# A change to a kernel

A Trainium2 kernel in Tile for eight cores. Each change is traced through the code before it is run; then its result is given, and at the end why.

## The inputs

From the reference program:

~~~python
kernel_name = 'mk_cond_resid_d2_seqx_r2_f672d7'
_drawn_inputs = setup_float32
def setup_float32(seed: int=0):
    np.random.seed(seed)
    _w = jnp.asarray
    def _rec_inputs():
        import jax
        import jax.numpy as jnp
        _rk = jax.random.key(0)
        x = -0.000125 + 0.9999 * jax.random.normal(jax.random.fold_in(_rk, 1), (16, 512, 512), jnp.float32)
        _lenS = 512 - jax.random.randint(jax.random.fold_in(_rk, 7), (16,), 0, max(1, 512 // 4) + 1, jnp.int32)
        _lenS2 = 512 - jax.random.randint(jax.random.fold_in(_rk, 8), (16,), 0, max(1, 512 // 4) + 1, jnp.int32)
        cond_1024 = -0.00493535 + 1.00056 * jax.random.normal(jax.random.fold_in(_rk, 11), (16, 512), jnp.float32)
        return (x, cond_1024)
    x, cond_1024 = _rec_inputs()
    def _L0_cond_setup():
        import jax, jax.numpy as jnp
        import numpy as np
        import math
        N, T, D, H = (64, 256, 512, 512)
        key = jax.random.key(0)
        k1, k2, k3, k4 = jax.random.split(key, 4)
        x = jax.random.normal(k1, (N, T, D), dtype=jnp.float32)
        h0 = jax.random.normal(k2, (N, H), dtype=jnp.float32)
        Wx = jax.random.normal(k3, (D, 4 * H), dtype=jnp.float32) / math.sqrt(D)
        Wh = jax.random.normal(k4, (H, 4 * H), dtype=jnp.float32) / math.sqrt(H)
        b = jnp.zeros((4 * H,), dtype=jnp.float32)
        return {'x': x, 'h0': h0, 'Wx': Wx, 'Wh': Wh, 'b': b}
    _L0_cond_all = _L0_cond_setup()
    _L0_cond_in = {k: v for k, v in _L0_cond_all.items() if k in ('Wx', 'Wh', 'b')}
    del _L0_cond_all
    def _L1_cond_setup():
        import jax, jax.numpy as jnp
        import numpy as np
        N, T, D, H = (128, 256, 512, 512)
        key = jax.random.key(0)
        k1, k2, k3, k4 = jax.random.split(key, 4)
        x = jax.random.normal(k1, (N, T, D), dtype=jnp.float32)
        h0 = jax.random.normal(k2, (N, H), dtype=jnp.float32)
        Wx = jax.random.normal(k3, (D, H), dtype=jnp.float32) / np.sqrt(D)
        Wh = jax.random.normal(k4, (H, H), dtype=jnp.float32) / np.sqrt(H)
        b = jnp.zeros((H,), dtype=jnp.float32)
        return {'x': x, 'h0': h0, 'Wx': Wx, 'Wh': Wh, 'b': b}
    _L1_cond_all = _L1_cond_setup()
    _L1_cond_in = {k: v for k, v in _L1_cond_all.items() if k in ('Wx', 'Wh', 'b')}
    del _L1_cond_all
    return {'x': x, 'cond_1024': cond_1024, 'L0_cond_Wx': _L0_cond_in['Wx'], 'L0_cond_Wh': _L0_cond_in['Wh'], 'L0_cond_b': _L0_cond_in['b'], 'L1_cond_Wx': _L1_cond_in['Wx'], 'L1_cond_Wh': _L1_cond_in['Wh'], 'L1_cond_b': _L1_cond_in['b']}
def setup_float32(seed=0):
    import zlib
    import numpy as np
    out = dict(_drawn_inputs(seed))
    spreads = {'L0_cond_b': (0.0, 0.1), 'L1_cond_b': (0.0, 0.1)}
    factors = {}
    for name, (base, spread) in spreads.items():
        noise = np.random.default_rng([zlib.crc32(name.encode()), seed]).standard_normal(out[name].shape)
        drawn = base * np.exp(spread * noise) if base else spread * noise
        out[name] = jnp.asarray(drawn.astype(out[name].dtype))
    for name, factor in factors.items():
        out[name] = (out[name] * factor).astype(out[name].dtype)
    return out
def setup_inputs():
    return {k: jnp.asarray(v).astype(jnp.bfloat16) for k, v in setup_float32(0).items()}
~~~

## The kernel

This version passes the check below.

~~~python
import concourse.bass as bass
import concourse.tile as tile
from concourse import mybir
from concourse.kernels.custom_comms.operand import get_peer_info
from concourse.libnrt import ArmIdentity
from concourse.masks import make_identity
AF = mybir.ActivationFunctionType
ALU = mybir.AluOpType
BF = mybir.dt.bfloat16
F32 = mybir.dt.float32
NB = 4
T = 512
XB = 32
NXB = T // XB
GROUPS = [32] * 14 + [16] * 3 + [8, 4, 4]
START = [sum(GROUPS[:i]) for i in range(len(GROUPS))]
NG = len(GROUPS)
PIECES = [(n,) for n in GROUPS[:-1]] + [(2, 1, 1)]
TAIL = sum(n <= 8 for n in GROUPS)
PB = [(0, 8), (8, 32)] + [(i * XB, (i + 1) * XB) for i in range(1, NXB)]
NPB = len(PB)
XCHUNKS = [(1, 4), (4, 8), (8, 12), (12, 16)]
ORDER = [
    ("g", 0, 0, 0), ("g", 0, 2, 0), ("f", 0, 0, 0), ("B", 0, 2, 0), ("g", 0, 1, 0), ("f", 0, 2, 0), ("B", 0, 1, 0),
    ("f", 0, 1, 0), ("f", 2, 0, 0), ("g", 2, 0, 0), ("f", 2, 1, 0), ("g", 2, 1, 0), ("g", 2, 2, 0), ("g", 1, 0, 0),
    ("B", 0, 3, 0), ("f", 2, 2, 0), ("f", 1, 2, 0), ("f", 1, 0, 0), ("f", 3, 0, 0), ("f", 3, 2, 0), ("g", 3, 0, 0),
    ("f", 2, 3, 0), ("f", 1, 3, 0), ("g", 3, 2, 0), ("f", 3, 1, 0), ("g", 1, 2, 0), ("f", 1, 1, 0), ("f", 3, 3, 0),
    ("g", 3, 1, 0), ("f", 0, 3, 0), ("g", 1, 1, 0), ("o", 2, 0, 0), ("o", 1, 0, 0), ("o", 3, 0, 0), ("o", 0, 0, 0),
    ("g", 2, 3, 0), ("g", 0, 3, 0), ("o", 2, 2, 0), ("g", 3, 3, 0), ("g", 1, 3, 0), ("o", 1, 2, 0), ("o", 0, 2, 0),
    ("o", 3, 2, 0), ("A", 0, 2, 1), ("o", 2, 3, 0), ("A", 0, 1, 1), ("o", 2, 1, 0), ("o", 1, 1, 0), ("A", 0, 0, 1),
    ("o", 0, 1, 0), ("o", 3, 1, 0), ("o", 3, 3, 0), ("o", 0, 3, 0), ("o", 1, 3, 0), ("A", 0, 3, 1), ("B", 0, 0, 1),
]
ACT_ORDER = [
    ("Ao", 3, -1), ("T", 3, -1), ("Af", 0, 0), ("Af", 2, 0), ("Ag", 0, 0), ("Ag", 2, 0), ("Af", 1, 0),
    ("Af", 3, 0), ("Ag", 1, 0), ("Ao", 0, 0), ("T", 0, 0), ("T", 2, 0), ("Ag", 3, 0), ("Ao", 2, 0),
    ("T", 1, 0), ("Ao", 1, 0),
]
DVE_ORDER = [
    ("H", 1, -1), ("H", 3, -1), ("M", 0, 0), ("M", 2, 0), ("S", 0, 0), ("S", 2, 0), ("M", 1, 0),
    ("M", 3, 0), ("S", 1, 0), ("H", 0, 0), ("S", 3, 0), ("H", 2, 0),
]
SLOT = {"g": 0, "i": 1, "f": 2, "o": 3}
RG = 4
COL = {"i": 0, "f": 512, "o": 1024, "g": 1536}
ARMS = 128
def input_shard_spec():
    return {
        "x": (("core_b", "hbm"), None, None),
        "cond_1024": (("core_b", "hbm"), None),
    }
class Streams:
    def __init__(self, tc, tag, engines):
        self.engines = engines
        self.sem = {e: tc.alloc_semaphore(f"{tag}_{e}") for e in engines}
        self.sems = list(self.sem.values())
        self.total = {}
        self.by = {}
        self.pos = {}
        self.ops = {e: [] for e in engines}
    def add(self, e, key, waits, fn, signal=True, sem=None, n=None):
        op = {"waits": waits, "fn": fn, "sem": None, "know": None}
        if signal:
            s = sem or self.sem[e]
            self.total[s] = self.total.get(s, 0) + 1
            self.by.setdefault(s, []).append(op)
            self.pos[key] = (s, n or self.total[s])
            op["sem"] = s
            op["n"] = n or self.total[s]
        self.ops[e].append(op)
    def reduce(self):
        at = {e: 0 for e in self.engines}
        know = {e: {} for e in self.engines}
        fired = {}
        makers = {}
        for s, ops in self.by.items():
            for op in ops:
                makers.setdefault((s, op["n"]), []).append(op)
        moved = True
        while moved:
            moved = False
            for e in self.engines:
                while at[e] < len(self.ops[e]):
                    op = self.ops[e][at[e]]
                    need = {}
                    for key in op["waits"]:
                        s, n = key[1:] if key[0] == "ext" else self.pos.get(key, (None, 0))
                        if n > 0:
                            need[s] = max(n, need.get(s, 0))
                    if any(s in self.total and fired.get(s, 0) < n for s, n in need.items()):
                        break
                    k = know[e]
                    new = {s: n for s, n in need.items() if n > k.get(s, 0)}
                    told = {}
                    for s, n in new.items():
                        for m in makers.get((s, n), []):
                            for s2, n2 in m["know"].items():
                                if s2 != s:
                                    told[s2] = max(n2, told.get(s2, 0))
                    op["need"] = [(s, n) for s, n in new.items() if told.get(s, 0) < n]
                    for s, n in list(new.items()) + list(told.items()):
                        k[s] = max(n, k.get(s, 0))
                    op["know"] = dict(k)
                    if op["sem"] is not None:
                        fired[op["sem"]] = fired.get(op["sem"], 0) + 1
                    at[e] += 1
                    moved = True
        assert all(at[e] == len(self.ops[e]) for e in self.engines), "the static orders deadlock"
    def emit(self, e):
        eng = self.engines[e]
        rank = {self.sem[o]: i for i, o in enumerate(("act", "pe", "dve"))}
        rank[self.sem[e]] = -1
        for op in self.ops[e]:
            items = sorted(op["need"], key=lambda it: rank.get(it[0], -2))
            for sem, n in items[:-1]:
                eng.wait_ge(sem, n)
            ins = op["fn"]()
            if items:
                ins.wait_op(items[-1][0], items[-1][1], "sem-ge")
            if op["sem"] is not None:
                ins.then_inc(op["sem"], 1)
def kernel(tc, ins, outs):
    nc = tc.nc
    pe, act, dve, pool, sp = nc.tensor, nc.scalar, nc.vector, nc.gpsimd, nc.sync
    out = outs[0]
    pid = nc.partition_id()
    with tc.sbuf_pool(name="sb", bufs=1) as sb, tc.psum_pool(name="ps", bufs=1) as ps, \
            tc.tile_pool(name="dram", bufs=1, space=bass.MemoryType.DRAM) as dr:
        Wh0 = sb.tile([128, 4, 2048], BF, name="Wh0")
        Wx0 = sb.tile([128, 4, 2048], BF, name="Wx0")
        Wh1 = sb.tile([128, 4, 512], BF, name="Wh1")
        Wx1 = sb.tile([128, 4, 512], BF, name="Wx1")
        ident = sb.tile([128, 128], BF, name="ident")
        ones = sb.tile([128, 128], BF, name="ones")
        b1m = sb.tile([128, 512], BF, name="b1m")
        b0r = sb.tile([16, 128], BF, name="b0r")
        c0r = sb.tile([NB, 512], BF, name="c0r")
        c0T = sb.tile([128, 4, NB], BF, name="c0T")
        xs0 = sb.tile([128, 512], BF, name="xs0")
        xs = sb.tile([128, NXB, 512], BF, name="xs")
        xT = sb.tile([128, NXB, 4, NB, XB], BF, name="xT")
        xW = sb.tile([128, T, 4, 16], BF, name="xW")
        Ht = sb.tile([128, T * 16], BF, name="Ht")
        x1 = [sb.tile([128, 32, 16], BF, name=f"x1_{i}") for i in range(2)]
        h1 = [sb.tile([128, 32, 16], BF, name=f"h1_{i}") for i in range(2)]
        y = [sb.tile([128, 4, NB, 32], BF, name=f"y_{i}") for i in range(2)]
        x1t = [sb.tile([128, 16, n], BF, name=f"x1t{i}") for i, n in enumerate(GROUPS[-TAIL:])]
        h1t = [sb.tile([128, 16, n], BF, name=f"h1t{i}") for i, n in enumerate(GROUPS[-TAIL:])]
        yt = [sb.tile([(4 if g < NG - TAIL else 16) * n, 512], BF, name=f"yt{g}") for g, n in enumerate(GROUPS)]
        gath = [dr.tile([3, 4 * n, 512], BF, name=f"gath{g}") for g, n in enumerate(GROUPS[:NG - TAIL])]
        GI = [[sb.tile([128, 24], F32, name=f"GI{j}{p}") for p in range(2)] for j in range(4)]
        FO = [[sb.tile([128, 2 * NB], F32, name=f"FO{j}{p}") for p in range(2)] for j in range(4)]
        Ct = [[sb.tile([128, 12], F32, name=f"C{j}{p}") for p in range(2)] for j in range(4)]
        Tt = [[sb.tile([128, NB], F32, name=f"T{j}{p}") for p in range(2)] for j in range(4)]
        zero = sb.tile([128, 512], BF, name="zero")
        B = [ps.tile([128, 512], F32, name=f"B{i}") for i in range(8)]
        act.dma_start(out=xs0[:], in_=ins["x"][:, 0:XB, :])
        act.dma_start(out=b0r[:], in_=ins["L0_cond_b"][:].rearrange("(m p) -> m p", p=128))
        act.dma_start(out=c0r[:], in_=ins["cond_1024"][:, :])
        make_identity(nc, ident[:])
        for j in range(4):
            for p in range(2):
                dve.memset(Ct[j][p][:], 0.0)
                dve.memset(GI[j][p][:], 0.0)
                dve.memset(GI[j][p][:].rearrange("p (d b three) -> p d b three", d=2, three=3)[:, 0, :, 1], 1.0)
                dve.memset(GI[j][p][:].rearrange("p (d b three) -> p d b three", d=2, three=3)[:, 1, :, 0], 1.0)
        pool.memset(ones[:], 1.0)
        pool.memset(b1m[:], 0.0)
        pool.memset(zero[:], 0.0)
        for k in range(4):
            pe.matmul(B[4][:, k * 128:(k + 1) * 128], xs0[:, k * 128:(k + 1) * 128], ident[:], start=True, stop=True)
        dve.tensor_copy(xT[:, 0].rearrange("p k b t -> p (k b t)"), B[4][:])
        dve.tensor_scalar_mul(b0r[0:4, :], b0r[0:4, :], 0.5)
        for k in range(4):
            pe.matmul(B[5][:, k * NB:(k + 1) * NB], c0r[:, k * 128:(k + 1) * 128], ident[0:NB, 0:NB], start=True, stop=True)
        dve.tensor_copy(c0T[:], B[5][:, 0:16].rearrange("p (k b) -> p k b", k=4))
        l0 = Streams(tc, "l0", {"pe": pe, "act": act, "dve": dve})
        both = [tc.alloc_semaphore(f"both{j}") for j in range(4)]
        l1 = Streams(tc, "l1", {"pe": pe, "act": act, "dve": dve})
        fin = tc.alloc_semaphore("fin")
        outsem = tc.alloc_semaphore("outsem")
        sent = tc.alloc_semaphore("sent")
        zsem = tc.alloc_semaphore("zsem")
        xsem = [tc.alloc_semaphore(f"xsem{i}") for i in range(len(XCHUNKS))]
        wsem = tc.alloc_semaphore("wsem")
        wxsem = [tc.alloc_semaphore(f"wxsem{i}") for i in range(4)]
        whsem = {g: tc.alloc_semaphore(f"whsem_{g}") for g in "ifog"}
        xwsem = [tc.alloc_semaphore(f"xwsem{i}") for i in range(NPB)]
        hsem = [[tc.alloc_semaphore(f"hsem{g}_{i}") for i in range(len(PIECES[g]))] for g in range(NG)]
        gsem = [tc.alloc_semaphore(f"gsem{g}") for g in range(NG)]
        at = {}
        for k in range(ARMS):
            arm = ArmIdentity(k, n=ARMS)
            at[arm.logical] = arm.pa
        PAIR, GATHER = 8, 16
        def hid(t, k):
            if t < 0:
                return c0T[:, k, :]
            return Ht[:, t * 16 + k * NB:t * 16 + (k + 1) * NB]
        def group(m, t):
            lo = t - (t - m * RG // 8) % RG
            return max(lo, 0), min(lo + RG, T)
        left = {}
        def l0_pe(ty, k, j, t):
            m = j if ty in "gA" else 4 + j
            lo, hi = group(m, t)
            bank = B[m]
            if ty in "AB":
                if t == lo:
                    free = ("Ag", j, t - 1) if ty == "A" else ("Ao", j, t - 1)
                    s0 = 0 if ty == "A" else 2 * NB
                    arrived = [("ext", xwsem[blk], PAIR) for blk, (b0, b1) in enumerate(PB) if b0 < hi and b1 > lo]
                    l0.add("pe", ("A", m, t), [free] + arrived, lambda: pe.matmul(
                        bank[:, 0:(hi - lo) * 2 * NB], ident[:], xW[:, lo:hi, j, s0:s0 + 2 * NB], start=True, stop=False, skip_group_check=True), signal=False)
                return
            free = {"g": ("Ag", j, t - 1), "f": ("Ao", j, t - 1), "o": ("Af", j, t)}[ty]
            left[(ty, j, t)] = left.get((ty, j, t), 0) + 1
            last = left[(ty, j, t)] == 4
            gates = {"g": "gi", "f": "f", "o": "o"}[ty]
            for n, g in enumerate(gates):
                c = COL[g] + j * 128
                d = ((t - lo) * 2 + SLOT[g] % 2) * NB
                fin_mm = last and n == len(gates) - 1
                end = fin_mm and t == hi - 1 and ty != "f"
                loaded = ("scale", k) if g == "i" else ("ext", whsem[g], 16)
                l0.add("pe", ("P" + ty, j, t), [("H", k, t - 1), free, loaded], lambda d=d, c=c, end=end: pe.matmul(
                    bank[:, d:d + NB], Wh0[:, k, c:c + 128], hid(t - 1, k), start=False, stop=end, skip_group_check=True), signal=fin_mm)
        def l0_ew(kind, j, t):
            p, q = t % 2, (t + 1) % 2
            gi = GI[j][p][:]
            by3 = gi.rearrange("p (d b three) -> p d b three", d=2, three=3)
            C3 = Ct[j][p][:].rearrange("p (b three) -> p b three", three=3)[:, :, 2]
            Cp = Ct[j][q][:].rearrange("p (b three) -> p b three", three=3)[:, :, 2]
            F, O, TT = FO[j][p][:, 0:NB], FO[j][p][:, NB:2 * NB], Tt[j][p]
            dg = (t - group(j, t)[0]) * 2 * NB
            df = (t - group(4 + j, t)[0]) * 2 * NB
            if kind == "Ag":
                dst = bass.AP(gi.tensor, gi.offset + 2, [gi.ap[0], [11, 2], [3, NB]])
                l0.add("act", (kind, j, t), [("Pg", j, t)], lambda: act.activation(
                    dst, B[j][:, dg:dg + 2 * NB].rearrange("p (d b) -> p d b", d=2), AF.Tanh), sem=both[j], n=2 * t + 2)
            elif kind == "Af":
                l0.add("act", (kind, j, t), [("Pf", j, t)], lambda: act.activation(F, B[4 + j][:, df:df + NB], AF.Sigmoid))
            elif kind == "Ao":
                l0.add("act", (kind, j, t), [("Po", j, t)], lambda: act.activation(O, B[4 + j][:, df + NB:df + 2 * NB], AF.Sigmoid))
            elif kind == "T":
                l0.add("act", (kind, j, t), [("S", j, t)], lambda: act.activation(TT[:], C3, AF.Tanh, scale=0.5))
            elif kind == "M":
                l0.add("dve", (kind, j, t), [("Af", j, t)], lambda: dve.tensor_tensor(by3[:, 1, :, 2], F, Cp, ALU.mult), sem=both[j], n=2 * t + 2)
            elif kind == "S":
                l0.add("dve", (kind, j, t), [("M", j, t), ("Ag", j, t)], lambda: dve.tensor_tensor_scan(
                    Ct[j][p][:], gi[:, 0:12], gi[:, 12:24], 0.0, ALU.mult, ALU.add))
            elif kind == "H":
                l0.add("dve", (kind, j, t), [("T", j, t), ("Ao", j, t)], lambda: dve.tensor_tensor(hid(t, j), O, TT[:], ALU.mult))
        for k in range(4):
            l0.add("dve", ("scale", k), [("ext", whsem["i"], 16)], lambda k=k: dve.tensor_scalar_mul(
                Wh0[:, k, 0:512], Wh0[:, k, 0:512], 0.5))
        for n in range(-2, T + 2):
            for ty, k, j, off in ORDER:
                if 0 <= n + off < T:
                    l0_pe(ty, k, j, n + off)
            for kind, j, off in ACT_ORDER + DVE_ORDER:
                if 0 <= n + off < T:
                    l0_ew(kind, j, n + off)
        for k in range(4):
            l1.add("dve", ("scale", k), [("ext", wxsem[k], 16)], lambda k=k: dve.tensor_scalar_mul(
                Wx0[:, k, 0:512], Wx0[:, k, 0:512], 0.5))
        def project(blk, j, k, gates):
            lo, hi = PB[blk]
            n = NB * (hi - lo)
            for g in gates:
                loaded = ("scale", k) if g == "i" else ("ext", wxsem[k], 16)
                c, d = COL[g] + j * 128, SLOT[g] * n
                last_mm = k == 3 and g == gates[-1]
                l1.add("pe", ("pp", blk, j), [loaded, ("tc", lo // XB)], lambda c=c, d=d, last_mm=last_mm: pe.matmul(
                    B[j][:, d:d + n], Wx0[:, k, c:c + 128], xT[:, lo // XB, k, :, lo % XB:lo % XB + hi - lo],
                    start=False, stop=last_mm, skip_group_check=True), signal=last_mm)
        def begin(blk, j):
            n = NB * (PB[blk][1] - PB[blk][0])
            sel = ident[0:16, 0:16].rearrange("p (g j) -> p j g", g=4)[:, j]
            for d, gates, m in ((0, 1, 3), (n, 1, 0), (2 * n, 2, 1)):
                l1.add("pe", None, [("ev", blk - 1, j)], lambda d=d, gates=gates, m=m: pe.matmul(
                    B[j][:, d:d + gates * n], b0r[:], sel[:, m:m + gates].unsqueeze(2).to_broadcast([16, gates, n]),
                    start=(d == 0), stop=False, skip_group_check=True), signal=False)
        def evacuate(blk, j):
            lo, hi = PB[blk]
            dst = xW[:, lo:hi, j, :].rearrange("p t c -> p c t")
            src = B[j][:, 0:16 * (hi - lo)].rearrange("p (c t) -> p c t", c=16)
            e, fn = ("act", act.copy) if j % 2 == 0 else ("dve", dve.tensor_copy)
            l1.add(e, ("ev", blk, j), [("pp", blk, j)], lambda: fn(dst, src))
        for blk, (lo, hi) in enumerate(PB):
            xb = lo // XB
            if xb > 0:
                ch = next(i for i, (c0, c1) in enumerate(XCHUNKS) if c0 <= xb < c1)
                bank = B[4 + xb % 2]
                for k in range(4):
                    l1.add("pe", ("tp", xb), [("ext", xsem[ch], 64), ("tc", xb - 2)], lambda bank=bank, k=k, xb=xb: pe.matmul(
                        bank[:, k * 128:(k + 1) * 128], xs[:, xb, k * 128:(k + 1) * 128], ident[:], start=True, stop=True), signal=(k == 3))
                l1.add("dve", ("tc", xb), [("tp", xb)], lambda bank=bank, xb=xb: dve.tensor_copy(
                    xT[:, xb].rearrange("p k b t -> p (k b t)"), bank[:]))
            if blk == 0:
                for j in range(4):
                    begin(blk, j)
                for k in range(4):
                    for j in range(4):
                        project(blk, j, k, "gfoi")
            else:
                for j in range(4):
                    begin(blk, j)
                    for k in range(4):
                        project(blk, j, k, "gfoi")
            for j in range(4):
                evacuate(blk, j)
        R = [B[0], B[1]]
        Y = [B[2], B[3]]
        free_banks = [("ext", wsem, 48), ("ev", NPB - 1, 2), ("ev", NPB - 1, 3)]
        def bias(bank, G, waits):
            for j in range(4):
                l1.add("pe", None, waits, lambda j=j: pe.matmul(
                    bank[:, 0:G * 16].rearrange("p (t c) -> p t c", c=16)[:, :, j * NB:(j + 1) * NB], b1m[:, j * 128:(j + 1) * 128],
                    ones[:, 0:G * NB].rearrange("p (t b) -> p t b", b=NB), start=(j == 0), stop=False, skip_group_check=True), signal=False)
        def inputs(bank, lo, n, src, waits, key):
            for j in range(4):
                for k in range(4):
                    l1.add("pe", key, waits, lambda j=j, k=k: pe.matmul(
                        bank[:, lo * 16:(lo + n) * 16].rearrange("p (t c) -> p t c", c=16)[:, :, j * NB:(j + 1) * NB],
                        Wx1[:, k, j * 128:(j + 1) * 128], src(k), start=False, stop=False, skip_group_check=True),
                        signal=(j == 3 and k == 3))
        def add_x(key, dst, t0, G, waits):
            blk, tb = divmod(t0, XB)
            l1.add("dve", key, waits, lambda: dve.tensor_tensor(
                dst.rearrange("p t (k b) -> p t k b", k=4),
                Ht[:, t0 * 16:(t0 + G) * 16].rearrange("p (t k b) -> p t k b", k=4, b=NB),
                xT[:, blk, :, :, tb:tb + G].rearrange("p k b t -> p t k b"), ALU.add))
        def step(t, bank, c, dst, waits):
            for j in range(4):
                for k in range(4):
                    l1.add("pe", ("r", t), [("h", t - 1)], lambda j=j, k=k: pe.matmul(
                        bank[:, c * 16 + j * NB:c * 16 + (j + 1) * NB], Wh1[:, k, j * 128:(j + 1) * 128],
                        state[t - 1][:, k * NB:(k + 1) * NB], start=False, stop=(j == 3 and k == 3), skip_group_check=True),
                        signal=(j == 3 and k == 3))
            l1.add("act", ("h", t), [("r", t)] + waits, lambda: act.activation(dst, bank[:, c * 16:(c + 1) * 16], AF.Tanh))
            state[t] = dst
        def finish_long(g):
            G, yg, Yb = GROUPS[g], y[g % 2], Y[g % 2]
            xg, hc = x1[g % 2][:, 0:G, :], h1[g % 2][:, 0:G, :]
            l1.add("dve", ("y", g), [("h", START[g] + G - 1), ("tr", g - 2)], lambda: dve.tensor_tensor(
                yg[:].rearrange("p k b t -> p k (b t)")[:, :, 0:NB * G].rearrange("p k (b t) -> p t k b", b=NB),
                xg.rearrange("p t (k b) -> p t k b", k=4),
                hc.rearrange("p t (k b) -> p t k b", k=4), ALU.add))
            for k in range(4):
                l1.add("pe", ("tr", g), [("y", g), ("cp", g - 2)], lambda k=k: pe.matmul(
                    Yb[0:NB * G, k * 128:(k + 1) * 128], yg[:, k].rearrange("p b t -> p (b t)")[:, 0:NB * G], ident[:],
                    start=True, stop=True, skip_group_check=True), signal=(k == 3))
            l1.add("dve", ("cp", g), [("tr", g)], lambda: dve.tensor_copy(yt[g][:], Yb[0:NB * G, :]))
        def finish_short(g):
            G = GROUPS[g]
            for buf, keys, done_ in ((x1t[g - NG], [("x1", g), ("cp", g - 2)], False), (h1t[g - NG], [("h", START[g] + G - 1)], True)):
                for k in range(4):
                    bk = (Y[g % 2], B[4 + g % 2])[k // 2]
                    l1.add("pe", (("tr_lo", g), ("tr", g))[k // 2], keys, lambda k=k, bk=bk, buf=buf, done_=done_: pe.matmul(
                        bk[0:NB * G, k % 2 * 128:(k % 2 + 1) * 128], buf[:, k * NB:(k + 1) * NB, :].rearrange("p b t -> p (b t)"), ident[:],
                        start=(not done_ and k % 2 == 0), stop=done_, skip_group_check=True), signal=(done_ and k % 2 == 1))
            l1.add("dve", ("cp_lo", g), [("tr_lo", g)], lambda: dve.tensor_copy(yt[g][0:NB * G, 0:256], Y[g % 2][0:NB * G, 0:256]))
            e = "act" if g == NG - 1 else "dve"
            l1.add(e, ("cp", g), [("tr", g)], lambda: (act.copy if g == NG - 1 else dve.tensor_copy)(
                yt[g][0:NB * G, 256:512], B[4 + g % 2][0:NB * G, 0:256]))
        state = {-1: c0T[:].rearrange("p k b -> p (k b)")}
        T1 = START[NG - TAIL]
        unfinished, piece = None, 0
        for g, (t0, G) in enumerate(zip(START, GROUPS)):
            if g == NG - TAIL - 1:
                for bank in B[6], B[7]:
                    bias(bank, T - T1, free_banks)
                    blk, tb = divmod(T1, XB)
                    inputs(bank, 0, T - T1, lambda k, blk=blk, tb=tb: xT[:, blk, k, :, tb:tb + T - T1].rearrange("p b t -> p t b"), [], None)
            if g < NG - TAIL:
                bank, xg, hc = R[g % 2], x1[g % 2], h1[g % 2]
                add_x(("x1", g), xg[:, 0:G, :], t0, G, [("ext", hsem[g][0], PAIR), ("pr", g - 2), ("y", g - 2)])
                bias(bank, G, [("h", START[g - 1] - 1 if g > 0 else -1)] + free_banks)
                inputs(bank, 0, G, lambda k, xg=xg, G=G: xg[:, 0:G, k * NB:(k + 1) * NB], [("x1", g)], ("pr", g))
                for tl in range(G):
                    step(t0 + tl, bank, tl, hc[:, tl, :], [("y", g - 2)])
                if g < NG - TAIL - 1:
                    finish_long(g)
                else:
                    unfinished = lambda g=g: finish_long(g)
                continue
            t = t0
            for n, sem in zip(PIECES[g], hsem[g]):
                bank = B[6 + piece % 2]
                piece += 1
                arrived = ("ext", sem, PAIR)
                add_x(("x1", g), x1t[g - NG].rearrange("p c t -> p t c")[:, t - t0:t - t0 + n, :], t, n, [arrived])
                inputs(bank, t - T1, n, lambda k, t=t, n=n: Ht[:, t * 16:(t + n) * 16].rearrange("p (t c) -> p t c", c=16)[:, :, k * NB:(k + 1) * NB],
                       [arrived], None)
                for i in range(n):
                    step(t, bank, t - T1, h1t[g - NG].rearrange("p c t -> p t c")[:, t - t0, :], [])
                    if unfinished:
                        unfinished()
                    unfinished = None
                    t += 1
            unfinished = lambda g=g: finish_short(g)
        unfinished()
        rest = [zero, Wh0, Wx0, Wh1, Wx1, ident, ones, b1m, b0r, c0T, xs, xT, xW, Ht] + x1 + h1 + x1t + h1t + y + B
        for j in range(4):
            for p in range(2):
                rest += [GI[j][p], FO[j][p], Ct[j][p], Tt[j][p]]
        done = {(fin, 5): rest}
        for g in range(NG):
            done[(outsem, g + 1)] = [yt[g]] + gath[g:g + 1]
        l0.reduce()
        l1.reduce()
        with tc.tile_critical(done=done):
            for name, eng in (("pe", pe), ("act", act), ("dve", dve)):
                with eng.If(pid >= 4):
                    l0.emit(name)
                with eng.If(pid < 4):
                    l1.emit(name)
                eng.drain().then_inc(fin, 1)
            Wx_v = ins["L0_cond_Wx"][:, :].rearrange("(k p) c -> p k c", p=128)
            Wh_v = ins["L0_cond_Wh"][:, :].rearrange("(k p) c -> p k c", p=128)
            sp.dma_start(out=Wx0[:, 0, :], in_=Wx_v[:, 0, :]).then_inc(wxsem[0], 16)
            with sp.If(pid >= 4):
                for g in "igfo":
                    sl = slice(COL[g], COL[g] + 512)
                    sp.dma_start(out=Wh0[:, :, sl], in_=Wh_v[:, :, sl]).then_inc(whsem[g], 16)
                for sem in [wxsem[0]] + list(whsem.values()):
                    sp.wait_ge(sem, 16)
            with sp.If(pid < 4):
                for q in range(1, 4):
                    sp.dma_start(out=Wx0[:, q, :], in_=Wx_v[:, q, :]).then_inc(wxsem[q], 16)
                for i, (lo, hi) in enumerate(XCHUNKS):
                    for b in range(NB):
                        sp.dma_start(out=xs[b * XB:(b + 1) * XB, lo:hi, :],
                                     in_=ins["x"][b, lo * XB:hi * XB, :].rearrange("(n t) d -> t n d", t=XB)).then_inc(xsem[i], 16)
                    if i == 0:
                        sp.dma_start(out=Wx1[:], in_=ins["L1_cond_Wx"][:, :].rearrange("(k p) c -> p k c", p=128)).then_inc(wsem, 16)
                        sp.dma_start(out=Wh1[:], in_=ins["L1_cond_Wh"][:, :].rearrange("(k p) c -> p k c", p=128)).then_inc(wsem, 16)
                        sp.dma_start(out=b1m[0:1, :], in_=ins["L1_cond_b"][:].unsqueeze(0)).then_inc(wsem, 16)
                for sem, n in [(q, 16) for q in wxsem] + [(q, 64) for q in xsem] + [(wsem, 48)]:
                    sp.wait_ge(sem, n)
            sp.drain().then_inc(fin, 1)
            for arm in pool.switch_core_id(n=ARMS):
                rank = arm.logical % 8
                chip = arm.logical - rank
                def send(dst, src, sem, to, engines):
                    peer = get_peer_info(arm.pa, at[chip + to])
                    mask = peer.peer_dma_mask
                    assert mask.bit_count() == engines, (arm, to, hex(mask))
                    pool.remote_dma(dst, src, remote_sem=sem, local_sem=sent, pid=peer.peer_pid,
                                    routing_id=peer.peer_routing_id, dma_engine_mask=mask)
                    return engines
                def clear():
                    if rank >= 4:
                        for g in range(NG):
                            pool.memset(yt[g][0:4 * GROUPS[g], :], 0.0)
                    for g in range(NG - TAIL, NG):
                        n = 4 * GROUPS[g]
                        pool.dma_start(out=yt[g][n:4 * n, :], in_=zero[0:3 * n, :]).then_inc(zsem, 16)
                    for g in range(NG - TAIL):
                        pool.dma_start(out=gath[g][:].rearrange("r p d -> p r d"),
                                       in_=zero[0:4 * GROUPS[g], :].unsqueeze(1).to_broadcast([4 * GROUPS[g], 3, 512])).then_inc(zsem, 16)
                    pool.wait_ge(zsem, 16 * NG)
                    pool.drain()
                total = 0
                if rank >= 4:
                    clear()
                    pool.sem_inc(outsem, NG)
                    for g, t0 in enumerate(START):
                        for n, sem in zip(PIECES[g], hsem[g]):
                            pool.wait_ge(l0.sem["dve"], max(l0.pos[("H", k, t0 + n - 1)][1] for k in range(4)))
                            sl = Ht[:, t0 * 16:(t0 + n) * 16]
                            total += send(sl, sl, sem, rank - 4, PAIR)
                            t0 += n
                else:
                    for blk, (lo, hi) in enumerate(PB):
                        pool.wait_ge(l1.sem["act"], l1.pos[("ev", blk, 2)][1])
                        pool.wait_ge(l1.sem["dve"], l1.pos[("ev", blk, 3)][1])
                        sl = xW[:, lo:hi].rearrange("p t j c -> p (t j c)")
                        total += send(sl, sl, xwsem[blk], rank + 4, PAIR)
                    if rank > 0:
                        clear()
                    for g in range(NG):
                        for key in ("cp_lo", g), ("cp", g):
                            if key in l1.pos:
                                pool.wait_ge(*l1.pos[key])
                        if rank == 0:
                            pool.wait_ge(gsem[g], 3 * GATHER)
                        else:
                            n = 4 * GROUPS[g]
                            dst = gath[g][rank - 1] if g < NG - TAIL else yt[g][rank * n:(rank + 1) * n, :]
                            total += send(dst, yt[g][0:n, :], gsem[g], 0, GATHER)
                        pool.sem_inc(outsem, 1)
                if total:
                    pool.wait_ge(sent, total)
            pool.drain().then_inc(fin, 1)
        for g, (t0, G) in enumerate(zip(START, GROUPS)):
            if g < NG - TAIL:
                for b in range(NB):
                    sp.dma_start(out=out[b, t0:t0 + G, :], in_=yt[g][b * G:(b + 1) * G, :])
                sp.dma_start(out=out[4:16, t0:t0 + G, :], in_=gath[g][:].rearrange("r (b t) d -> (r b) t d", b=NB))
            else:
                sp.dma_start(out=out[:, t0:t0 + G, :], in_=yt[g][:])
~~~

## The check

Each version is built for the chip and then run in the instruction-level simulator with its race detector on. The run must end, and the outputs must be finite and agree with the reference within bounds. A version can fail by a data race, a semaphore race, a deadlock, NaN or inf, wrong values, a read of memory that it has not written, or a refusal by the build. The simulator fills memory that was never written with NaN and refuses most reads of bytes that still belong to an earlier tile. Tile gives a tile its slot at its first write; tiles of one tag take their slots in the order in which the code first writes them, while other ready work may be reordered; a deadlock over slots is found when the kernel is built. The race detector takes semaphore waits and drains, with what follows from them, as order. Queue order serves between TensorE's matmuls and transposes, except in the row-tile case below; on another engine it does not order a compute instruction's write after an earlier compute instruction's read, whatever the distance. It also counts as data races, when nothing orders them, two engines on one PSUM bank and 32-partition quadrant, reads included; two matmuls from different row tiles of one tiling mode into one bank and quadrant; and two Pool instructions in which different Q7 cores both read or both write the same 16 partitions, the cores being counted from each operand's start partition. A wait on an engine's compute instruction covers its earlier compute instructions. Most reads of SBUF or PSUM bytes last written under another tensor's name are refused, padding included.

## Change 1, to the kernel above

~~~diff
--- before.py
+++ after.py
@@ -17,7 +17,7 @@
 NG = len(GROUPS)
 PIECES = [(n,) for n in GROUPS[:-1]] + [(2, 1, 1)]
 TAIL = sum(n <= 8 for n in GROUPS)
-PB = [(0, 8), (8, 32)] + [(i * XB, (i + 1) * XB) for i in range(1, NXB)]
+PB = [(0, 6), (6, 16), (16, 32)] + [(i * XB, (i + 1) * XB) for i in range(1, NXB)]
 NPB = len(PB)
 XCHUNKS = [(1, 4), (4, 8), (8, 12), (12, 16)]
 ORDER = [
@@ -134,6 +134,7 @@
         b1m = sb.tile([128, 512], BF, name="b1m")
         b0r = sb.tile([16, 128], BF, name="b0r")
         c0r = sb.tile([NB, 512], BF, name="c0r")
+        scratch = sb.tile([128, 16], BF, name="scratch")
         c0T = sb.tile([128, 4, NB], BF, name="c0T")
         xs0 = sb.tile([128, 512], BF, name="xs0")
         xs = sb.tile([128, NXB, 512], BF, name="xs")
@@ -155,7 +156,6 @@
         B = [ps.tile([128, 512], F32, name=f"B{i}") for i in range(8)]
         act.dma_start(out=xs0[:], in_=ins["x"][:, 0:XB, :])
         act.dma_start(out=b0r[:], in_=ins["L0_cond_b"][:].rearrange("(m p) -> m p", p=128))
-        act.dma_start(out=c0r[:], in_=ins["cond_1024"][:, :])
         make_identity(nc, ident[:])
         for j in range(4):
             for p in range(2):
@@ -170,9 +170,6 @@
             pe.matmul(B[4][:, k * 128:(k + 1) * 128], xs0[:, k * 128:(k + 1) * 128], ident[:], start=True, stop=True)
         dve.tensor_copy(xT[:, 0].rearrange("p k b t -> p (k b t)"), B[4][:])
         dve.tensor_scalar_mul(b0r[0:4, :], b0r[0:4, :], 0.5)
-        for k in range(4):
-            pe.matmul(B[5][:, k * NB:(k + 1) * NB], c0r[:, k * 128:(k + 1) * 128], ident[0:NB, 0:NB], start=True, stop=True)
-        dve.tensor_copy(c0T[:], B[5][:, 0:16].rearrange("p (k b) -> p k b", k=4))
         l0 = Streams(tc, "l0", {"pe": pe, "act": act, "dve": dve})
         both = [tc.alloc_semaphore(f"both{j}") for j in range(4)]
         l1 = Streams(tc, "l1", {"pe": pe, "act": act, "dve": dve})
@@ -182,6 +179,9 @@
         zsem = tc.alloc_semaphore("zsem")
         xsem = [tc.alloc_semaphore(f"xsem{i}") for i in range(len(XCHUNKS))]
         wsem = tc.alloc_semaphore("wsem")
+        c0sem = tc.alloc_semaphore("c0sem")
+        sent0 = tc.alloc_semaphore("sent0")
+        readysem = tc.alloc_semaphore("readysem")
         wxsem = [tc.alloc_semaphore(f"wxsem{i}") for i in range(4)]
         whsem = {g: tc.alloc_semaphore(f"whsem_{g}") for g in "ifog"}
         xwsem = [tc.alloc_semaphore(f"xwsem{i}") for i in range(NPB)]
@@ -199,7 +199,15 @@
         def group(m, t):
             lo = t - (t - m * RG // 8) % RG
             return max(lo, 0), min(lo + RG, T)
+        def initial(stream, keys, waits):
+            for k in range(4):
+                stream.add("pe", "c0", [("ext", c0sem, 16)] + waits, lambda k=k: pe.matmul(
+                    B[5][:, k * NB:(k + 1) * NB], c0r[:, k * 128:(k + 1) * 128], ident[0:NB, 0:NB], start=True, stop=True), signal=(k == 3))
+            stream.add("dve", keys[0], ["c0"], lambda: dve.tensor_copy(c0T[:], B[5][:, 0:16].rearrange("p (k b) -> p k b", k=4)))
+            for key in keys[1:]:
+                stream.pos[key] = stream.pos[keys[0]]
         left = {}
+        initial(l0, [("H", k, -1) for k in range(4)] + [("Ao", 1, -1)], [])
         def l0_pe(ty, k, j, t):
             m = j if ty in "gA" else 4 + j
             lo, hi = group(m, t)
@@ -309,6 +317,7 @@
                         project(blk, j, k, "gfoi")
             for j in range(4):
                 evacuate(blk, j)
+        initial(l1, [("h", -1)], [("tc", NXB - 1)])
         R = [B[0], B[1]]
         Y = [B[2], B[3]]
         free_banks = [("ext", wsem, 48), ("ev", NPB - 1, 2), ("ev", NPB - 1, 3)]
@@ -400,7 +409,7 @@
                     t += 1
             unfinished = lambda g=g: finish_short(g)
         unfinished()
-        rest = [zero, Wh0, Wx0, Wh1, Wx1, ident, ones, b1m, b0r, c0T, xs, xT, xW, Ht] + x1 + h1 + x1t + h1t + y + B
+        rest = [zero, Wh0, Wx0, Wh1, Wx1, ident, ones, b1m, b0r, c0r, scratch, c0T, xs, xT, xW, Ht] + x1 + h1 + x1t + h1t + y + B
         for j in range(4):
             for p in range(2):
                 rest += [GI[j][p], FO[j][p], Ct[j][p], Tt[j][p]]
@@ -411,23 +420,25 @@
         l1.reduce()
         with tc.tile_critical(done=done):
             for name, eng in (("pe", pe), ("act", act), ("dve", dve)):
+                with eng.If(pid < 4):
+                    l1.emit(name)
                 with eng.If(pid >= 4):
                     l0.emit(name)
-                with eng.If(pid < 4):
-                    l1.emit(name)
                 eng.drain().then_inc(fin, 1)
             Wx_v = ins["L0_cond_Wx"][:, :].rearrange("(k p) c -> p k c", p=128)
             Wh_v = ins["L0_cond_Wh"][:, :].rearrange("(k p) c -> p k c", p=128)
             sp.dma_start(out=Wx0[:, 0, :], in_=Wx_v[:, 0, :]).then_inc(wxsem[0], 16)
+            sp.dma_start(out=c0r[:], in_=ins["cond_1024"][:, :]).then_inc(c0sem, 16)
             with sp.If(pid >= 4):
                 for g in "igfo":
                     sl = slice(COL[g], COL[g] + 512)
                     sp.dma_start(out=Wh0[:, :, sl], in_=Wh_v[:, :, sl]).then_inc(whsem[g], 16)
-                for sem in [wxsem[0]] + list(whsem.values()):
+                for sem in [wxsem[0], c0sem] + list(whsem.values()):
                     sp.wait_ge(sem, 16)
             with sp.If(pid < 4):
                 for q in range(1, 4):
                     sp.dma_start(out=Wx0[:, q, :], in_=Wx_v[:, q, :]).then_inc(wxsem[q], 16)
+                sp.wait_ge(sent0, 2 * PAIR)
                 for i, (lo, hi) in enumerate(XCHUNKS):
                     for b in range(NB):
                         sp.dma_start(out=xs[b * XB:(b + 1) * XB, lo:hi, :],
@@ -436,17 +447,17 @@
                         sp.dma_start(out=Wx1[:], in_=ins["L1_cond_Wx"][:, :].rearrange("(k p) c -> p k c", p=128)).then_inc(wsem, 16)
                         sp.dma_start(out=Wh1[:], in_=ins["L1_cond_Wh"][:, :].rearrange("(k p) c -> p k c", p=128)).then_inc(wsem, 16)
                         sp.dma_start(out=b1m[0:1, :], in_=ins["L1_cond_b"][:].unsqueeze(0)).then_inc(wsem, 16)
-                for sem, n in [(q, 16) for q in wxsem] + [(q, 64) for q in xsem] + [(wsem, 48)]:
+                for sem, n in [(q, 16) for q in wxsem + [c0sem]] + [(q, 64) for q in xsem] + [(wsem, 48)]:
                     sp.wait_ge(sem, n)
             sp.drain().then_inc(fin, 1)
             for arm in pool.switch_core_id(n=ARMS):
                 rank = arm.logical % 8
                 chip = arm.logical - rank
-                def send(dst, src, sem, to, engines):
+                def send(dst, src, sem, to, engines, local=sent):
                     peer = get_peer_info(arm.pa, at[chip + to])
                     mask = peer.peer_dma_mask
                     assert mask.bit_count() == engines, (arm, to, hex(mask))
-                    pool.remote_dma(dst, src, remote_sem=sem, local_sem=sent, pid=peer.peer_pid,
+                    pool.remote_dma(dst, src, remote_sem=sem, local_sem=local, pid=peer.peer_pid,
                                     routing_id=peer.peer_routing_id, dma_engine_mask=mask)
                     return engines
                 def clear():
@@ -465,6 +476,7 @@
                 if rank >= 4:
                     clear()
                     pool.sem_inc(outsem, NG)
+                    pool.wait_ge(readysem, PAIR)
                     for g, t0 in enumerate(START):
                         for n, sem in zip(PIECES[g], hsem[g]):
                             pool.wait_ge(l0.sem["dve"], max(l0.pos[("H", k, t0 + n - 1)][1] for k in range(4)))
@@ -472,11 +484,15 @@
                             total += send(sl, sl, sem, rank - 4, PAIR)
                             t0 += n
                 else:
+                    send(scratch[:], zero[:, 0:16], readysem, rank + 4, PAIR, sent0)
                     for blk, (lo, hi) in enumerate(PB):
                         pool.wait_ge(l1.sem["act"], l1.pos[("ev", blk, 2)][1])
                         pool.wait_ge(l1.sem["dve"], l1.pos[("ev", blk, 3)][1])
                         sl = xW[:, lo:hi].rearrange("p t j c -> p (t j c)")
-                        total += send(sl, sl, xwsem[blk], rank + 4, PAIR)
+                        if blk == 0:
+                            send(sl, sl, xwsem[blk], rank + 4, PAIR, sent0)
+                        else:
+                            total += send(sl, sl, xwsem[blk], rank + 4, PAIR)
                     if rank > 0:
                         clear()
                     for g in range(NG):
~~~

### Trace

1. The hunks in order:
   - `PB` now starts (0,6),(6,16),(16,32), so `NPB` goes from 17 to 18.
   - `scratch` [128,16] is a new SBUF tile.
   - The `c0r` load on ACT is removed.
   - The early matmuls into B[5] and the copy to `c0T` are removed.
   - Semaphores `c0sem`, `sent0`, `readysem` are new, and `xwsem` gains one entry.
   - `initial` is added and called for l0 before its steps and for l1 after the blocks.
   - `rest` gains `c0r` and `scratch`.
   - l1 is emitted before l0.
   - SP loads `c0r` and waits for `c0sem`; on ranks 0-3 it waits for `sent0` before the x chunks.
   - `send` gains `local`.
   - Ranks 4-7 wait for `readysem`. Ranks 0-3 send `scratch` first, and block 0's send counts on `sent0`.

2. `PB` by hand.
   - Block 0: n = 4·6 = 24, the bias pieces start at columns 0, 24, 48, and the last gate ends at 96. `evacuate` reads `16 * (hi - lo)` = 96 columns.
   - Block 1: n = 40, 160 columns, xT slice 6:16. Block 2: n = 64, 256 columns, slice 16:32. Block 3 is (32,64), n = 128, 512 columns, a full 2 KiB bank.
   - Does transposing shift? `xb = lo // XB` is 0 for blocks 0-2 and blk-2 afterwards, so each of 1..15 occurs once. Bank reuse still goes through `("ev", blk - 1, j)`, and the numbers agree throughout.

3. Could a layer-0 group read part of xW too early? For m = 0 the group (4,8) meets blocks 0 and 1, and `arrived` collects every blk with `b0 < hi and b1 > lo`, so two waits of 8. For m = 4 the offset is 2 and the groups are (0,2),(2,6),(6,10); (2,6) needs block 0 only. The last group of m = 0 is (508,512), in block 17. Each block has its own `xwsem` with one sender of 8 increments, so no wait can be met by the wrong block.

4. The removed pre-critical code carried automatic waits: load → matmul → copy → readers of `c0T`. Replacements:
   - SP `c0r` DMA `.then_inc(c0sem, 16)`.
   - Matmuls wait `("ext", c0sem, 16)`; 16 is the whole increment of the one DMA, which the Trainium skill's DMA page requires for "all landed".
   - The copy waits on `"c0"`, signalled at k == 3. Its test `key[0] == "ext"` sees "c" and takes `self.pos.get`.

   `c0r` is written under its own name before any read.

5. l0 readers of `c0T`. P matmuls at t = 0 wait on `("H", k, t - 1)` = `("H", k, -1)`, now aliased to the copy's count 1 on the l0 DVE semaphore. Formerly the key was absent and gave 0; now it is a true wait. `H` counts on that semaphore shift by one, and Pool reads them from `l0.pos`, so they follow.

6. l0 and bank B[5]: can PE open the t = 0 group while DVE reads B[5]? B[5] is m = 5, j = 1. `group(5,0)` gives (0,2), so `("B",0,1,0)` at n = 0 has t == lo and `free = ("Ao", 1, -1)`, which is aliased to the copy. All other B[5] writers come later in the PE stream. That entry matmul has start=True, which restarts the bank after the copy. No collision.

7. l0 stream order: PE's first ops are the four matmuls and DVE's first is the copy, ahead of the `scale` ops. `c0sem` is external and is issued by SP before its `If`, so no cycle arises.

8. l1 and B[5]. Transposes for odd xb use B[5], the last being xb = 15, and `initial` waits for `("tc", 15)`, the DVE copy out of B[5]. The copy to `c0T` gives `("h", -1)`. `step(0)` waits for it, and `bias` for g = 0 and g = 1 also names `("h", -1)`. The next B[5] use is `finish_short` at g = 17, waiting on `("x1", 17)`, a later DVE op than the copy, and a wait on an engine's compute instruction covers its earlier compute instructions. Closed.

9. `sent0` on ranks 0-3: the scratch send gives 8, block 0 gives 8, and SP waits `2 * PAIR` = 16, the total, so partial sums cannot satisfy it. Does this wait form a cycle? Block 0 needs `wxsem[0..3]`, whose DMAs SP has issued before the wait, `("tc", 0)`, which is unset and counts as nothing, and the pre-critical xT, b0r and ident. ACT's and DVE's early l1 ops are block 0's evacuations and the Wx0 scaling. Nothing there needs xs, so Pool sends and SP goes on. `sent` keeps `total` without these two sends, so the final wait matches.

10. `readysem`: rank r sends to r + 4, whose Pool waits for 8. The send is unconditional and first on ranks 0-3, so it arrives. The rank ≥ 4 wait comes after `clear()` and depends on nothing from that rank. One sender, one wait: unambiguous.

11. `scratch` has one remote writer and no reader; Pool's readysem wait and drain precede `fin`, and it stands in `rest`. Its source `zero[:, 0:16]` is written by a memset before the critical block, and `clear` also only reads `zero`. The source read ends before `sent0` reaches 16, ahead of SP's drain. The shape equals a one-step Ht piece, 128 × 16 bf16, so the remote DMA form matches one in use.

12. Emission order l1/l0: a core runs only one branch. The l0 `initial` matmuls lack `skip_group_check`, and the last l1 group on B[5] before them in program text is `finish_short` for g = 19. It has `stop=done_` True on both column ranges. How the check tracks groups over an `If` is not printed.

13. Space: `scratch` adds 32 bytes per partition and `c0r` existed already. Semaphores visibly allocated come to 90, against the 256 on the core, of which some are reserved.

14. Completion: `fin` still gets five increments, and SP additionally waits for `c0sem` on both branches.

15. Weighing: every removed order has a replacement, and no certain fault appears. The riskiest new access is the DVE read of B[5] on layer-0 cores beside PE's first group there, closed by `[("H", k, -1) for k in range(4)] + [("Ao", 1, -1)]`. The forecast is that the version should pass, with the group check as a small remaining risk.

Verdict before the run: it passes the check (chance of passing: 85 in 100).

### Result

The version passed the check.

## Why change 1 passed

A near version failed with a semaphore race:

~~~text
concourse.bass_interp.WorkerRaceCondition: Worker process crashed during simulation: 1 (exit code 1), 2 (exit code 1), 3 (exit code 1), 4 (exit code 1)
Worker 1 raised bass_rust.SemaphoreRace: Pool (I-59715) increments semaphore 113 from 16 to 24 and is not ordered after SP (I-59319)'s wait for it >= 16, which can be met by Pool (I-59709) (incremented it to 8), Pool (I-59712) (incremented it to 16) and also by Pool (I-59712) (incremented it to 16) and this update: on hardware the wait may pass after either.
(The other workers' errors are in this exception's `raised`, and on stderr.)
~~~

From that version to this one (the hunks that bear on the fault; 4 others are left out):

~~~diff
--- before.py
+++ after.py
@@ -181,4 +181,5 @@
         wsem = tc.alloc_semaphore("wsem")
         c0sem = tc.alloc_semaphore("c0sem")
+        sent0 = tc.alloc_semaphore("sent0")
         readysem = tc.alloc_semaphore("readysem")
         wxsem = [tc.alloc_semaphore(f"wxsem{i}") for i in range(4)]
@@ -438,5 +439,5 @@
                 for q in range(1, 4):
                     sp.dma_start(out=Wx0[:, q, :], in_=Wx_v[:, q, :]).then_inc(wxsem[q], 16)
-                sp.wait_ge(sent, 2 * PAIR)
+                sp.wait_ge(sent0, 2 * PAIR)
                 for i, (lo, hi) in enumerate(XCHUNKS):
                     for b in range(NB):
@@ -453,9 +454,9 @@
                 rank = arm.logical % 8
                 chip = arm.logical - rank
-                def send(dst, src, sem, to, engines):
+                def send(dst, src, sem, to, engines, local=sent):
                     peer = get_peer_info(arm.pa, at[chip + to])
                     mask = peer.peer_dma_mask
                     assert mask.bit_count() == engines, (arm, to, hex(mask))
-                    pool.remote_dma(dst, src, remote_sem=sem, local_sem=sent, pid=peer.peer_pid,
+                    pool.remote_dma(dst, src, remote_sem=sem, local_sem=local, pid=peer.peer_pid,
                                     routing_id=peer.peer_routing_id, dma_engine_mask=mask)
                     return engines
@@ -483,10 +485,13 @@
                             t0 += n
                 else:
-                    total += send(scratch[:], zero[:, 0:16], readysem, rank + 4, PAIR)
+                    send(scratch[:], zero[:, 0:16], readysem, rank + 4, PAIR, sent0)
                     for blk, (lo, hi) in enumerate(PB):
                         pool.wait_ge(l1.sem["act"], l1.pos[("ev", blk, 2)][1])
                         pool.wait_ge(l1.sem["dve"], l1.pos[("ev", blk, 3)][1])
                         sl = xW[:, lo:hi].rearrange("p t j c -> p (t j c)")
-                        total += send(sl, sl, xwsem[blk], rank + 4, PAIR)
+                        if blk == 0:
+                            send(sl, sl, xwsem[blk], rank + 4, PAIR, sent0)
+                        else:
+                            total += send(sl, sl, xwsem[blk], rank + 4, PAIR)
                     if rank > 0:
                         clear()
~~~

The easiest place to break was SP's new wait before the x chunks on ranks 0-3. In this version `sp.wait_ge(sent0, 2 * PAIR)` asks for 16. Exactly two sends name `sent0`: the scratch send and block 0's send, 8 each. So 16 is also that semaphore's final value.

The near version waited on `sent`, which every later Pool send raises as well. The message says Pool (I-59715) takes semaphore 113 from 16 to 24 and is not ordered after SP (I-59319)'s wait for 16. That third update is block 1's send, since Pool issues the scratch, block 0 and block 1 sends in that order, 8 each, and the first two account for 8 and 16. On hardware the wait could pass on a mix of increments.

The rule that decides the case is this: an increment that a wait did not count must be ordered after the wait or after the increments that the wait counted. The Trainium skill's DMA page gives the physical ground: with two DMAs in flight on one semaphore, early completions of one can fill the count of the other.

On the sending core, blocks 1 to 17 now raise `sent` and not `sent0`, and the wait on `sent` asks for the full `total`. The new wait makes no cycle, because SP issues the `wxsem` loads before it and block 0 needs no `xs`.

The trace in hindsight. The forecast was right. Step 9 decided it: it noted that 16 is the total of `sent0`, so that partial sums cannot satisfy the wait, and it tested the wait for a cycle. The near version's message shows the fault that this prevents. Recounted: 18 blocks, column ends 96, 160, 256 and 512, and 90 semaphores all hold. Step 15 named the DVE read of B[5] as the riskiest access rather than the `sent0` split. Its closing line is sound, but the near run points at the semaphore. Step 12 left the group check over an `If` open, because its code is not printed; the pass settles it for this version.

To carry over. When a change adds a wait for the first few remote sends on a semaphore that later sends also raise, check that the awaited value is the semaphore's total or that the later increments are ordered after the wait or after the increments that it counts.
